# A change to a kernel

A Trainium2 kernel in Tile for eight cores. Each change is traced through the code before it is run; then its result is given, and at the end why.

## The inputs

From the reference program:

~~~python
kernel_name = 'mk_conv_preact_d2_conv_nchw64_3ab5a7'
_drawn_inputs = setup_float32
def setup_float32(seed: int = 0):
    np.random.seed(seed)
    _w = jnp.asarray
    def _rec_inputs():
        import jax
        import jax.numpy as jnp
        _gk = jax.random.key(0)
        x = -0.0002091 + 1 * jax.random.normal(jax.random.fold_in(_gk, 1), (32, 64, 112, 112), jnp.float32)
        return x
    x = _rec_inputs()
    def _L0_conv_setup():
        import jax, jax.numpy as jnp
        import numpy as np
        STRIDE = 1
        PADDING = 1
        key = jax.random.key(0)
        k1, k2 = jax.random.split(key)
        inp = jax.random.normal(k1, (32, 64, 112, 112), dtype=jnp.float32)
        fan_out = 64 * 3 * 3
        weight = jax.random.normal(k2, (64, 64, 3, 3), dtype=jnp.float32) * jnp.sqrt(2.0 / fan_out)
        alpha = jnp.ones((64, 1, 1, 1), dtype=jnp.float32)
        return {'input': inp, 'weight': weight, 'alpha': alpha}
    _L0_conv_all = _L0_conv_setup()
    _L0_conv_in = {k: v for k, v in _L0_conv_all.items() if k in ('weight', 'alpha', )}
    del _L0_conv_all
    def _L1_conv_setup():
        import jax, jax.numpy as jnp
        from jax import lax
        import numpy as np
        B, DIM, HF, H, W, P = (4, 64, 128, 256, 256, 8)
        key = jax.random.key(0)
        k0, k1, k2, k3, k4 = jax.random.split(key, 5)
        C2 = 2 * HF
        x = jax.random.normal(k0, (B, DIM, H, W), dtype=jnp.float32)
        w_in = jax.random.normal(k1, (C2, DIM), dtype=jnp.float32) * 0.05
        w_dw = jax.random.normal(k2, (C2, 1, 3, 3), dtype=jnp.float32) * 0.1
        fft_filt = 1.0 + 0.1 * jax.random.normal(k3, (C2, 1, 1, P, P // 2 + 1), dtype=jnp.float32)
        w_out = jax.random.normal(k4, (DIM, HF), dtype=jnp.float32) * 0.05
        return {'x': x, 'w_in': w_in, 'w_dw': w_dw, 'fft_filt': fft_filt, 'w_out': w_out}
    _L1_conv_all = _L1_conv_setup()
    _L1_conv_in = {k: v for k, v in _L1_conv_all.items() if k in ('w_in', 'w_dw', 'fft_filt', 'w_out', )}
    del _L1_conv_all
    return {
        "x": x,
        "L0_conv_weight": _L0_conv_in["weight"],
        "L0_conv_alpha": _L0_conv_in["alpha"],
        "L1_conv_w_in": _L1_conv_in["w_in"],
        "L1_conv_w_dw": _L1_conv_in["w_dw"],
        "L1_conv_fft_filt": _L1_conv_in["fft_filt"],
        "L1_conv_w_out": _L1_conv_in["w_out"],
    }
def setup_float32(seed=0):
    import zlib
    import numpy as np
    out = dict(_drawn_inputs(seed))
    spreads = {'L0_conv_alpha': (1.0, 0.2)}
    factors = {'L1_conv_w_in': 8.0, 'L1_conv_w_dw': 8.0, 'L1_conv_fft_filt': 8.0, 'L1_conv_w_out': 8.0}
    for name, (base, spread) in spreads.items():
        noise = np.random.default_rng([zlib.crc32(name.encode()), seed]).standard_normal(out[name].shape)
        drawn = base * np.exp(spread * noise) if base else spread * noise
        out[name] = jnp.asarray(drawn.astype(out[name].dtype))
    for name, factor in factors.items():
        out[name] = (out[name] * factor).astype(out[name].dtype)
    return out
def setup_inputs():
    return {k: jnp.asarray(v).astype(jnp.bfloat16) for k, v in setup_float32(0).items()}
~~~

## The kernel

This version passes the check below.

~~~python
from contextlib import ExitStack
import numpy as np
import ml_dtypes
import concourse.bass as bass
import concourse.tile as tile
from concourse import mybir
from concourse.libnrt import PhysicalAddress, get_dma_mask_from_physical, logical_to_physical_core_id
BF = mybir.dt.bfloat16
F32 = mybir.dt.float32
AF = mybir.ActivationFunctionType
ALU = mybir.AluOpType
AX = mybir.AxisListType
H = W = 112
HW = H * W
PH = 64
NB = 15
EPS = 1e-5
ALL = [list(range(8))]
def input_shard_spec():
    s = ("core_a", "core_b", "hbm")
    return {
        "x": (s, None, None, None),
        "L1_conv_w_dw": (s, None, None, None),
        "L1_conv_fft_filt": (s, None, None, None, None),
    }
def _cos_table():
    t = np.zeros((40, 9, 64), np.float64)
    for ky in range(8):
        for kx in range(5):
            w = (1.0 if kx in (0, 4) else 2.0) / 64.0
            for ty in range(3):
                for tx in range(3):
                    for dy in range(8):
                        for dx in range(8):
                            a = ky * (dy + ty - 1) + kx * (dx + tx - 1)
                            t[ky * 5 + kx, ty * 3 + tx, dy * 8 + dx] = w * np.cos(2 * np.pi * a / 8)
    return t
def _perm_table():
    t = np.zeros((128, 64, 128), np.float32)
    for oy in range(8):
        for ox in range(8):
            for iy in range(8):
                for ix in range(8):
                    d = ((oy + 4 - iy) % 8) * 8 + (ox + 4 - ix) % 8
                    for v in range(2):
                        t[v * 64 + d, ox * 8 + oy, v * 64 + iy * 8 + ix] = 1.0
    return t
def _group_tables():
    ab = np.zeros((128, 3, 128), np.float32)
    for m in range(128):
        for k in range(128):
            if k // 2 == m // 2:
                ab[k, 0, m] = 0.5
            for s in range(2):
                if k // 64 == s and (k % 64) // 2 == (m % 64) // 2:
                    ab[k, 1 + s, m] = 0.5
    return ab
def kernel(tc, ins, outs):
    nc = tc.nc
    out = outs[0]
    x = ins["x"]
    bf = ml_dtypes.bfloat16
    cos_np = np.repeat(_cos_table()[:, :, None, :], 2, axis=2).reshape(40, 9 * 128).astype(np.float32)
    cos_d = nc.inline_tensor(cos_np, name="cos_tab")
    perm_d = nc.inline_tensor(_perm_table().reshape(128, 64 * 128).astype(bf), name="perm_tab")
    grp_d = nc.inline_tensor(_group_tables().reshape(128, 384), name="grp_tab")
    id_d = nc.inline_tensor(np.eye(128).astype(bf), name="id_tab")
    xs = nc.dram_tensor("x1_spill", [2, 128, HW], BF)
    load = {"act": 0.0, "dve": 0.0}
    def evac(o, i, n):
        ca, cd = n * 0.84 + 60, n * 1.05 + 66
        if load["act"] + ca <= load["dve"] + cd:
            load["act"] += ca
            nc.scalar.copy(o, i)
        else:
            load["dve"] += cd
            nc.vector.tensor_copy(o, i)
    def arms():
        for arm in tc.SwitchCoreId([mybir.EngineType.Pool], n=128):
            rank = arm.logical % 8
            base = arm.logical - rank
            phys = [logical_to_physical_core_id(base + r) for r in range(8)]
            yield rank, phys, [get_dma_mask_from_physical(phys[r], phys[0]) for r in range(8)]
    def gather_store(E, p, y0, rlo, rhi):
        d = out[:, :, :, :].rearrange("(r q s) c h w -> q (s c) r (h w)", q=2, s=2)[p][:, 1:8]
        for rank, phys, masks in arms():
            if rank == 0:
                for r in range(rlo, rhi):
                    y = y0 + 8 * r
                    nc.gpsimd.dma_start(out=d[:, :, y * W:(y + 2) * W], in_=E[:, :, r - rlo, :])
    with tc.sbuf_pool(name="keep", bufs=1) as kp, tc.psum_pool(name="psum", bufs=8) as pp:
        def bank(dt=F32):
            return pp.tile([128, 512 if dt is F32 else 1024], dt, tag="ps", name="ps")
        A = kp.tile([128, 256, 104], BF, name="A")
        xn2 = [kp.tile([128, 211, PH], BF, name=f"xn2_{p}") for p in range(2)]
        ht = [kp.tile([128, 64 * 128 + 16], BF, name=f"h{k}") for k in range(2)]
        for k in range(2):
            nc.vector.memset(ht[k][:].rearrange("p (n x) -> p n x", x=16)[:, :, 0:16:15], 0.0)
        idt = kp.tile([128, 128], BF, name="idt")
        ident = idt[:]
        winT = kp.tile([128, 256], BF, name="winT")
        woutT = kp.tile([128, 64], BF, name="woutT")
        def gn_affine(pool, grp, mv2, which):
            pt = bank()
            nc.tensor.matmul(pt[:, 0:2], lhsT=grp[:, which, :], rhs=mv2[:], start=True, stop=True)
            gm = pool.tile([128, 2], F32, name="gm")
            nc.vector.tensor_copy(gm[:], pt[:, 0:2])
            m2 = pool.tile([128, 1], F32, name="m2")
            nc.vector.tensor_mul(m2[:], gm[:, 0:1], gm[:, 0:1])
            nc.vector.tensor_sub(m2[:], gm[:, 1:2], m2[:])
            nc.vector.tensor_scalar(out=m2[:], in0=m2[:], scalar1=0.0, scalar2=EPS, op0=ALU.max, op1=ALU.add)
            sb = pool.tile([128, 2], F32, name="sb")
            nc.scalar.activation(m2[:], m2[:], AF.Sqrt)
            nc.vector.reciprocal(sb[:, 0:1], m2[:])
            nc.vector.scalar_tensor_tensor(out=sb[:, 1:2], in0=gm[:, 0:1], scalar=-1.0, in1=sb[:, 0:1], op0=ALU.mult, op1=ALU.mult)
            return sb
        bands = [(p, b0, min(4, NB - b0)) for p in range(2) for b0 in range(0, NB, 4)]
        units = [(j, q) for j in range(len(bands)) for q in range(4)]
        def mix_items(u):
            j, q = units[u]
            p, b0, nr = bands[j]
            h = ht[u % 2][:, 0:8192].rearrange("p (c r s x) -> p c r s x", c=64, r=4, s=2)
            rows = [0, 2, 3][:nr - 1]
            items = []
            for r in rows:
                for xh in range(2):
                    def f(r=r, xh=xh):
                        pts = [bank(), bank()]
                        for k in range(7):
                            for s in range(2):
                                pr = slice(64 * s, 64 * s + 64)
                                nc.tensor.matmul(pts[s][:, k * 64:(k + 1) * 64],
                                                 lhsT=xn2[p][pr, (xh * 7 + k) * 15 + b0 + r:(xh * 7 + k) * 15 + b0 + r + 2, :].rearrange("p a b -> p (a b)"),
                                                 rhs=winT[pr, q * 64:(q + 1) * 64], start=True, stop=True)
                        for s in range(2):
                            evac(h[:, :, r, s, 1 + xh * 7:8 + xh * 7].rearrange("p c x -> p x c"),
                                 pts[s][:, 0:448].rearrange("p (x c) -> p x c", x=7), 448)
                        if r == 2 and xh == 1:
                            nc.gpsimd.tensor_copy(h[0:64, :, 1], h[64:128, :, 0])
                            nc.gpsimd.tensor_copy(h[64:128, :, 1], h[0:64, :, 2])
                    items.append(f)
            return items
        def prologue():
            load["act"] = load["dve"] = 0.0
            for f in mix_items(0):
                f()
            load["dve"] += 4000.0
        with tc.sbuf_pool(name="l0", bufs=2) as lp, tc.sbuf_pool(name="l0x", bufs=1) as lx, ExitStack() as stack:
            grp = lx.tile([128, 3, 128], F32, name="grp")
            wl0 = lx.tile([128, 6, 64], BF, name="wl0")
            xrs = [lx.tile([128, HW], BF, name="xr0"), None]
            Xt = [[lx.tile([128, 18, 114], BF, name=f"X{s}{k}") for k in range(2)] for s in range(2)]
            for s in range(2):
                for k in range(2):
                    nc.gpsimd.memset(Xt[s][k][:, :, 0:114:113], 0.0)
            def load_x(p):
                src = x[2 * p:2 * p + 2, :, :, :].rearrange("s c h w -> (s c) (h w)")
                for q in (0, 2, 1, 3):
                    (nc.sync if q < 2 else nc.scalar).dma_start(
                        out=xrs[p][:, q * 3136:(q + 1) * 3136], in_=src[:, q * 3136:(q + 1) * 3136])
            def stats_items(p, res):
                st = lp.tile([128, 18, 6], F32, name="st")
                ac = lp.tile([128, 2, 6], F32, name="ac")
                xr = xrs[p]
                items = []
                for j in range(18):
                    def f(j=j):
                        o = (j if j < 14 else j + 7) * 448
                        nc.vector.bn_stats(st[:, j, :], xr[:, o:o + 448])
                        if j % 2 and j < 12:
                            i = j // 2
                            o2 = (6272, 7168, 8064, 8960, 11200, 12096)[i]
                            n = (896, 896, 896, 448, 896, 448)[i]
                            junk = xn2[1][:, 130:144, :].rearrange("p a b -> p (a b)")
                            nc.scalar.activation(junk[:, 0:n], xr[:, o2:o2 + n], AF.Identity, accum_out=ac[:, 0, i:i + 1])
                            nc.scalar.activation(junk[:, 0:n], xr[:, o2:o2 + n], AF.Square, accum_out=ac[:, 1, i:i + 1])
                    items.append(f)
                def fin():
                    mv = lp.tile([128, 2], F32, name="mv")
                    nc.vector.bn_aggr(mv[:], st[:].rearrange("p a b -> p (a b)"))
                    mv2 = lp.tile([128, 2], F32, name="mv2")
                    e2 = lp.tile([128, 2], F32, name="e2")
                    nc.vector.reduce_sum(mv2[:], ac[:], axis=AX.X)
                    nc.vector.tensor_copy(e2[:, 0:1], mv[:, 0:1])
                    nc.vector.scalar_tensor_tensor(out=e2[:, 1:2], in0=mv[:, 0:1], scalar=mv[:, 0:1], in1=mv[:, 1:2], op0=ALU.mult, op1=ALU.add)
                    nc.vector.tensor_scalar(out=e2[:], in0=e2[:], scalar1=18.0 / 28, scalar2=None, op0=ALU.mult)
                    nc.vector.scalar_tensor_tensor(out=mv2[:], in0=mv2[:], scalar=1.0 / HW, in1=e2[:], op0=ALU.mult, op1=ALU.add)
                    res[p] = [gn_affine(lp, grp, mv2, 1 + s) for s in range(2)]
                items.append(fin)
                return items
            def spans(b):
                for hf in range(2):
                    f = max(0, 16 * b - 1 + hf)
                    l = min(H, 16 * b + 17 + hf)
                    yield hf, slice(64 * hf, 64 * hf + 64), f, l, f - (16 * b - 1 + hf), l - f
            nc.gpsimd.dma_start(out=idt[:], in_=id_d[:, :])
            nc.gpsimd.dma_start(out=grp[:], in_=grp_d[:, :].rearrange("p (a b) -> p a b", a=3))
            with tc.sbuf_pool(name="wprep", bufs=1) as wp:
                perm = xn2[1][:, 0:128, :].rearrange("p a b -> p (a b)").rearrange("p (o i) -> p o i", o=64)
                cosT = wp.tile([40, 9, 128], F32, name="cosT")
                sg = wp.tile([64, 64, 9], F32, name="sg")
                bw = wp.tile([64, 3, 4, 64], BF, name="bw")
                wr = wp.tile([64, 64, 9], BF, name="wr")
                al = wp.tile([64, 1], BF, name="al")
                nc.sync.dma_start(out=wr[:], in_=ins["L0_conv_weight"][:, :, :, :].rearrange("o i a b -> o i (a b)"))
                nc.sync.dma_start(out=al[:], in_=ins["L0_conv_alpha"][:, :, :, :].rearrange("o a b c -> o (a b c)"))
                ft = wp.tile([32, 40], BF, name="ft")
                nc.sync.dma_start(out=ft[:], in_=ins["L1_conv_fft_filt"][:, :, :, :, :].rearrange("c a b k l -> c (a b k l)"))
                wb = wp.tile([128, 32, 9], BF, name="wb")
                nc.sync.dma_start(out=wb[:].rearrange("p c t -> p (c t)"),
                                  in_=ins["L1_conv_w_dw"][:, :, :, :].rearrange("c a y x -> (c a y x)").partition_broadcast(128))
                nc.sync.dma_start(out=cosT[:], in_=cos_d[:, :].rearrange("k (t d) -> k t d", t=9))
                wi = wp.tile([128, 2, 2, 64], BF, name="wi")
                for r in range(2):
                    nc.sync.dma_start(out=wi[:, :, r, :], in_=ins["L1_conv_w_in"][:, :].rearrange("(t o) i -> o t i", t=2))
                wo = wp.tile([64, 128], BF, name="wo")
                nc.sync.dma_start(out=wo[:], in_=ins["L1_conv_w_out"][:, :])
                load_x(0)
                nc.gpsimd.dma_start(out=perm, in_=perm_d[:, :].rearrange("p (o i) -> p o i", o=64))
                Am = wp.tile([128, 32, 104], BF, name="Am")
                nc.gpsimd.memset(Am[:, :, 40:64], 0.0)
                alf = wp.tile([64, 1], F32, name="alf")
                nc.gpsimd.tensor_copy(alf[:], al[:])
                nc.gpsimd.tensor_scalar(out=sg[:], in0=wr[:], scalar1=0.0, scalar2=2.0, op0=ALU.is_ge, op1=ALU.mult)
                nc.gpsimd.memset(bw[:], 0.0)
                for dy in range(3):
                    nc.gpsimd.tensor_scalar(
                        out=bw[:, :, dy, :],
                        in0=sg[:, :, dy * 3:dy * 3 + 3].rearrange("o i b -> o b i"),
                        scalar1=-1.0, scalar2=alf[:, 0:1], op0=ALU.add, op1=ALU.mult)
                pt = bank(BF)
                nc.tensor.transpose(pt[0:40, 0:32], ft[:], ident[0:32, 0:32])
                ftT = wp.tile([40, 32], F32, name="ftT")
                nc.vector.tensor_copy(ftT[:], pt[0:40, 0:32])
                F = wp.tile([128, 9, 32], F32, name="F")
                pt = bank()
                for t in range(9):
                    nc.tensor.matmul(pt[:, t * 32:(t + 1) * 32], lhsT=cosT[:, t, :], rhs=ftT[:], start=True, stop=True)
                nc.vector.tensor_mul(F[:], pt[:, 0:288].rearrange("p (t c) -> p t c", t=9), wb[:].rearrange("p c t -> p t c"))
                X = wp.tile([128, 3, 5, 32], F32, name="Xs")
                Fv = F[:].rearrange("p (y x) c -> p y x c", y=3)
                nc.vector.tensor_add(X[:, :, 1, :], Fv[:, :, 0, :], Fv[:, :, 1, :])
                nc.vector.tensor_add(X[:, :, 4, :], Fv[:, :, 1, :], Fv[:, :, 2, :])
                nc.vector.tensor_add(X[:, :, 0, :], X[:, :, 1, :], Fv[:, :, 2, :])
                nc.vector.tensor_copy(X[:, :, 2, :], Fv[:, :, 0, :])
                nc.vector.tensor_copy(X[:, :, 3, :], Fv[:, :, 2, :])
                FP = wp.tile([128, 4, 5, 32], BF, name="FP")
                nc.gpsimd.memset(FP[:], 0.0)
                lo, hi = slice(0, 64), slice(64, 128)
                t01 = wp.tile([128, 5, 32], F32, name="t01")
                nc.vector.tensor_add(t01[lo], X[lo, 0], X[lo, 1])
                nc.vector.tensor_add(t01[hi], X[hi, 1], X[hi, 2])
                nc.vector.tensor_add(FP[lo, 0], t01[lo], X[lo, 2])
                nc.vector.tensor_copy(FP[lo, 1], t01[lo])
                nc.vector.tensor_copy(FP[lo, 2], X[lo, 0])
                nc.vector.tensor_copy(FP[hi, 1], X[hi, 2])
                nc.vector.tensor_copy(FP[hi, 2], t01[hi])
                nc.vector.tensor_add(FP[hi, 3], t01[hi], X[hi, 0])
                ycls = [0, 0, 0, 1, 2, 3, 3, 3]
                xcls = [{0: 0, 1: 0, 2: 0, 3: 1, 4: 2}, {3: 3, 4: 4, 5: 0, 6: 0, 7: 0}]
                work = [(s, ox) for s in range(2) for ox in sorted(xcls[s])]
                for w0 in range(0, 10, 2):
                    pt = bank()
                    for j in range(2):
                        s, ox = work[w0 + j]
                        for oy in range(8):
                            nc.tensor.matmul(pt[:, j * 256 + oy * 32:j * 256 + oy * 32 + 32], lhsT=perm[:, ox * 8 + oy, :],
                                             rhs=FP[:, ycls[oy], xcls[s][ox], :], start=True, stop=True)
                    for j in range(2):
                        s, ox = work[w0 + j]
                        nc.scalar.copy(Am[:, :, s * 40 + ox * 8:s * 40 + ox * 8 + 8],
                                       pt[:, j * 256:j * 256 + 256].rearrange("p (o c) -> p c o", o=8))
                for dx in range(3):
                    for hh in range(2):
                        pt = bank(BF)
                        nc.tensor.transpose(pt[0:128, 0:64], bw[:, dx, 2 * hh:2 * hh + 2, :].rearrange("o a b -> o (a b)"), ident[0:64, 0:64])
                        nc.scalar.copy(wl0[:, hh * 3 + dx, :], pt[0:128, 0:64])
                for t in range(2):
                    pt = bank(BF)
                    nc.tensor.transpose(pt[:, 0:128], wi[:, t].rearrange("o a b -> o (a b)"), ident)
                    nc.scalar.copy(winT[:].rearrange("p (q t c) -> p q t c", q=4, t=2)[:, :, t, :],
                                   pt[:, 0:128].rearrange("p (q c) -> p q c", q=4))
                pt = bank(BF)
                nc.tensor.transpose(pt[:, 0:64], wo[:], ident[0:64, 0:64])
                nc.scalar.copy(woutT[:], pt[:, 0:64])
                with tc.collective(replica_groups=ALL, shared_outs=[A[:]], sems=1) as ca:
                    inc = ca.remote_dma_broadcast_einops(
                        A[:].rearrange("p (r c) o -> p r (c o)", r=8), Am[:].rearrange("p c o -> p (c o)"),
                        remote_sem=ca.sems[0], repeat="R p f -> S p R f")
                    ca.wait_inc(ca.sems[0], inc, acquire=[A[:]])
                sbs = {}
                for f in stats_items(0, sbs):
                    f()
            nc.gpsimd.memset(xn2[0][:, 0:211:15, :], 0.0)
            lb = stack.enter_context(tc.sbuf_pool(name="l0b", bufs=1, reuse_waits="tile"))
            xrs[1] = lb.tile([128, HW], BF, name="xr1")
            load_x(1)
            side = []
            def norm_band(p, b):
                for s in range(2):
                    Xc, sb = Xt[s][(7 * p + b) % 2], sbs[p][s]
                    ps = slice(64 * s, 64 * s + 64)
                    for hf, pr, f, l, r0, n in spans(b):
                        eng = nc.vector if hf == 0 else nc.gpsimd
                        eng.tensor_scalar(out=Xc[pr, r0:r0 + n, 1:113],
                                          in0=xrs[p][ps, f * W:l * W].rearrange("p (r c) -> p r c", c=W),
                                          scalar1=sb[ps, 0:1], scalar2=sb[ps, 1:2], op0=ALU.mult, op1=ALU.add)
                        if r0:
                            nc.gpsimd.memset(Xc[pr, 0:r0, 1:113], 0.0)
                        if r0 + n < 18:
                            nc.gpsimd.memset(Xc[pr, r0 + n:18, 1:113], 0.0)
            def conv_band(p, b, acc):
                xr = xrs[p]
                y0 = 16 * b
                for g2 in range(2):
                    for g in range(2):
                        pt = bank()
                        r = g2 * 8 + g * 4
                        for k in range(6):
                            hh, dx = k // 3, k % 3
                            for s in range(2):
                                nc.tensor.matmul(pt[64 * s:64 * s + 64, 0:448], lhsT=wl0[:, k, :],
                                                 rhs=Xt[s][(7 * p + b) % 2][:, r + 2 * hh:r + 2 * hh + 4, dx:dx + 112],
                                                 start=(k == 0), stop=(k == 5))
                        o = (y0 + r) * W
                        nc.vector.tensor_add(xr[:, o:o + 448], pt[:, 0:448], xr[:, o:o + 448])
                        if side:
                            side.pop(0)()
                    o = (y0 + g2 * 8) * W
                    junk = xn2[1][:, 130:144, :].rearrange("p a b -> p (a b)")
                    i = 2 * b + g2
                    nc.scalar.activation(junk[:, 0:896], xr[:, o:o + 896], AF.Identity, accum_out=acc[:, 0, i:i + 1])
                    nc.scalar.activation(junk[:, 0:896], xr[:, o:o + 896], AF.Square, accum_out=acc[:, 1, i:i + 1])
                o = y0 * W
                nc.sync.dma_start(out=xs[p, :, o:o + 1792], in_=xr[:, o:o + 1792])
            def norm2_items(p, acc):
                got = {}
                def fin():
                    sm = lp.tile([128, 2], F32, name="sm")
                    nc.vector.reduce_sum(sm[:], acc[:], axis=AX.X)
                    nc.vector.tensor_scalar(out=sm[:], in0=sm[:], scalar1=1.0 / HW, scalar2=None, op0=ALU.mult)
                    got["sb"] = gn_affine(lp, grp, sm, 0)
                items = [fin]
                for py in range(14):
                    def f(py=py):
                        sb = got["sb"]
                        nc.vector.tensor_scalar(
                            out=xn2[p][:, 0:210, :].rearrange("p (x q) (y c) -> p x q y c", q=15, c=8)[:, :, 1 + py],
                            in0=xrs[p][:, py * 896:(py + 1) * 896].rearrange("p (y x c) -> p x y c", y=8, c=8),
                            scalar1=sb[:, 0:1], scalar2=sb[:, 1:2], op0=ALU.mult, op1=ALU.add)
                    items.append(f)
                return items
            side += stats_items(1, sbs)
            accs = [lp.tile([128, 2, 14], F32, name=f"acc{p}") for p in range(2)]
            seq = [(p, b) for p in range(2) for b in range(7)]
            norm_band(0, 0)
            for i, (p, b) in enumerate(seq):
                if i + 1 < 14:
                    norm_band(*seq[i + 1])
                conv_band(p, b, accs[p])
                if b == 6:
                    while side:
                        side.pop(0)()
                    side += norm2_items(p, accs[p])
            side.insert(1, lambda: nc.gpsimd.memset(xn2[1][:, 0:211:15, :], 0.0))
            prologue()
            while side:
                side.pop(0)()
        with (
            tc.sbuf_pool(name="l1h", bufs=1, reuse_waits="tile") as hp,
            tc.sbuf_pool(name="l1e", bufs=2, reuse_waits="tile") as ep,
            tc.sbuf_pool(name="l1g", bufs=2, reuse_waits="tile") as gg,
            tc.sbuf_pool(name="l1", bufs=2, reuse_waits="tile") as gp,
        ):
            land = [hp.tile([128, 7, 4, 2 * W], BF, name=f"land{k}") for k in range(2)]
            gts = {}
            def conv_items(u):
                j, q = units[u]
                p, b0, nr = bands[j]
                M = 32 * nr
                h = ht[u % 2]
                if q == 0:
                    gts[j] = gg.tile([128, PH, 128], BF, name="g")
                g = gts[j]
                items = []
                for c0 in range(0, 32, 8):
                    def f(c0=c0):
                        pts = [bank(), bank()]
                        for half in range(2):
                            for c in range(8):
                                ch = half * 128 + q * 32 + c0 + c
                                o = (half * 32 + c0 + c) * 128
                                nc.tensor.matmul(pts[half][0:M, c * 64:c * 64 + 64], lhsT=h[:, o:o + M], rhs=A[:, ch, 0:64],
                                                 start=True, stop=False)
                                nc.tensor.matmul(pts[half][0:M, c * 64 + 24:c * 64 + 64], lhsT=h[:, o + 1:o + 1 + M], rhs=A[:, ch, 64:104],
                                                 start=False, stop=True)
                        ge = ep.tile([128, 512], BF, name="ge")
                        nc.scalar.activation(ge[0:M, :], pts[0][0:M, :], AF.Gelu)
                        load["act"] += 512 * 0.84 + 60
                        load["dve"] += 512 * 1.05 + 66
                        cx = q * 32 + c0
                        nc.vector.tensor_mul(g[0:M, :, cx:cx + 8].rearrange("p o c -> p c o"),
                                             pts[1][0:M, :].rearrange("p (c o) -> p c o", o=PH),
                                             ge[0:M, :].rearrange("p (c o) -> p c o", o=PH))
                    items.append(f)
                return items
            def tail_part(j, q):
                p, b0, nr = bands[j]
                g = gts[j]
                M = 32 * nr
                rlo = 1 if b0 == 0 and q < 2 else 0
                rhi = nr - 1 if b0 + nr == NB and q >= 2 else nr
                y0 = 8 * b0 - 4 + 2 * q
                ref = {}
                def fetch():
                    ot = ref["ot"] = gp.tile([128, 4, 2 * W], BF, name="ot", bufs=4)
                    for r in range(rlo, rhi):
                        y = y0 + 8 * r
                        nc.sync.dma_start(out=ot[:, r, :], in_=xs[p, :, y * W:(y + 2) * W])
                def trans():
                    ref["gT"] = []
                    for i in range(2):
                        gT = gp.tile([128, 8, 128], BF, name="gT")
                        ref["gT"].append(gT)
                        pt = bank(BF)
                        for ox in range(8):
                            nc.tensor.transpose(pt[:, ox * 128:ox * 128 + M], g[0:M, ox * 8 + 2 * q + i, :], ident[0:M, 0:M])
                        nc.vector.tensor_copy(gT[:, :, 0:M], pt[:, :].rearrange("p (a b) -> p a b", b=128)[:, :, 0:M])
                        load["dve"] += 1024 * 0.53 + 66
                def proj():
                    ot = ref["ot"]
                    for i in range(2):
                        po = bank()
                        n = rhi - rlo
                        gv = ref["gT"][i][:].rearrange("p a (r s x) -> p s r x a", s=2, x=16)
                        for s in range(2):
                            nc.tensor.matmul(po[64 * s:64 * s + 64, 0:n * 120], lhsT=woutT[:],
                                             rhs=gv[:, s, rlo:rhi, 0:NB, :], start=True, stop=True)
                        ov = ot[:, rlo:rhi, i * W:i * W + W]
                        nc.vector.tensor_add(ov, po[:, 0:n * 120].rearrange("p (r w) -> p r w", w=120)[:, :, 4:116], ov)
                        load["dve"] += 448 * 1.05 + 66
                    send(p, y0, rlo, rhi, ot)
                return fetch, trans, proj
            sent = []
            def send(p, y0, rlo, rhi, ot):
                k = len(sent) % 2
                n = rhi - rlo
                sent.append((land[k], p, y0, rlo, rhi))
                with tc.collective(replica_groups=ALL, shared_outs=[land[k][:]], sems=1, stream=k, alternate_barrier_sems=True) as cc:
                    for rank, phys, masks in arms():
                        if rank:
                            t = PhysicalAddress.from_phys(phys[0])
                            cc.remote_dma(land[k][:, rank - 1, 0:n, :], ot[:, rlo:rhi, :], remote_sem=cc.sems[0],
                                          pid=t.pnc, routing_id=t.rid, dma_engine_mask=masks[rank])
                        else:
                            cc.wait_entry_barrier(synchronizes=[])
                            d = out[2 * p:2 * p + 2, :, :, :].rearrange("s c h w -> (s c) (h w)")
                            for r in range(rlo, rhi):
                                y = y0 + 8 * r
                                nc.gpsimd.dma_start(out=d[:, y * W:(y + 2) * W], in_=ot[:, r, :])
                            cc.wait_inc(cc.sems[0], sum(m.bit_count() for m in masks[1:]), acquire=[land[k][:]])
                if len(sent) > 1:
                    gather_store(*sent[-2])
            for u in range(len(units)):
                j, q = units[u]
                mi = mix_items(u + 1) if u + 1 < len(units) else []
                ci = conv_items(u)
                fe = tr = pj = None
                if j > 0:
                    fe, tr, pj = tail_part(j - 1, q)
                    fe()
                ci[0]()
                for f in mi[0:2]:
                    f()
                ci[1]()
                if tr:
                    tr()
                for f in mi[2:4]:
                    f()
                ci[2]()
                if pj:
                    pj()
                for f in mi[4:]:
                    f()
                ci[3]()
            parts = [tail_part(len(bands) - 1, q) for q in range(4)]
            for fe, tr, pj in parts:
                fe()
            parts[0][1]()
            for q in range(4):
                parts[q][2]()
                if q < 3:
                    parts[q + 1][1]()
            gather_store(*sent[-1])
~~~

## The check

Each version is built for the chip and then run in the instruction-level simulator with its race detector on. The run must end, and the outputs must be finite and agree with the reference within bounds. A version can fail by a data race, a semaphore race, a deadlock, NaN or inf, wrong values, a read of memory that it has not written, or a refusal by the build. The simulator fills memory that was never written with NaN and refuses most reads of bytes that still belong to an earlier tile. Tile gives a tile its slot at its first write; tiles of one tag take their slots in the order in which the code first writes them, while other ready work may be reordered; a deadlock over slots is found when the kernel is built.

## Change 1, to the kernel above

~~~diff
--- before.py
+++ after.py
@@ -81,13 +81,13 @@
             base = arm.logical - rank
             phys = [logical_to_physical_core_id(base + r) for r in range(8)]
             yield rank, phys, [get_dma_mask_from_physical(phys[r], phys[0]) for r in range(8)]
-    def gather_store(E, p, y0, rlo, rhi):
+    def gather_store(E, p, y0, n):
         d = out[:, :, :, :].rearrange("(r q s) c h w -> q (s c) r (h w)", q=2, s=2)[p][:, 1:8]
         for rank, phys, masks in arms():
             if rank == 0:
-                for r in range(rlo, rhi):
+                for r in range(n):
                     y = y0 + 8 * r
-                    nc.gpsimd.dma_start(out=d[:, :, y * W:(y + 2) * W], in_=E[:, :, r - rlo, :])
+                    nc.gpsimd.dma_start(out=d[:, :, y * W:(y + 4) * W], in_=E[:, :, r, :])
     with tc.sbuf_pool(name="keep", bufs=1) as kp, tc.psum_pool(name="psum", bufs=8) as pp:
         def bank(dt=F32):
             return pp.tile([128, 512 if dt is F32 else 1024], dt, tag="ps", name="ps")
@@ -136,8 +136,9 @@
                             evac(h[:, :, r, s, 1 + xh * 7:8 + xh * 7].rearrange("p c x -> p x c"),
                                  pts[s][:, 0:448].rearrange("p (x c) -> p x c", x=7), 448)
                         if r == 2 and xh == 1:
-                            nc.gpsimd.tensor_copy(h[0:64, :, 1], h[64:128, :, 0])
-                            nc.gpsimd.tensor_copy(h[64:128, :, 1], h[0:64, :, 2])
+                            nc.vector.tensor_copy(h[0:64, :, 1], h[64:128, :, 0])
+                            nc.vector.tensor_copy(h[64:128, :, 1], h[0:64, :, 2])
+                            load["dve"] += 1200
                     items.append(f)
             return items
         def prologue():
@@ -372,7 +373,7 @@
             tc.sbuf_pool(name="l1g", bufs=2, reuse_waits="tile") as gg,
             tc.sbuf_pool(name="l1", bufs=2, reuse_waits="tile") as gp,
         ):
-            land = [hp.tile([128, 7, 4, 2 * W], BF, name=f"land{k}") for k in range(2)]
+            land = [hp.tile([128, 7, 2, 4 * W], BF, name=f"land{k}") for k in range(2)]
             gts = {}
             def conv_items(u):
                 j, q = units[u]
@@ -404,60 +405,66 @@
                                              ge[0:M, :].rearrange("p (c o) -> p c o", o=PH))
                     items.append(f)
                 return items
+            gTs = {}
             def tail_part(j, q):
                 p, b0, nr = bands[j]
                 g = gts[j]
                 M = 32 * nr
-                rlo = 1 if b0 == 0 and q < 2 else 0
-                rhi = nr - 1 if b0 + nr == NB and q >= 2 else nr
-                y0 = 8 * b0 - 4 + 2 * q
+                hf, rp = q // 2, q % 2
+                rlo = max(2 * rp, 1 if b0 == 0 and hf == 0 else 0)
+                rhi = min(2 * rp + 2, nr - 1 if b0 + nr == NB and hf == 1 else nr)
+                n = rhi - rlo
+                y0 = 8 * (b0 + rlo) - 4 + 4 * hf
                 ref = {}
                 def fetch():
-                    ot = ref["ot"] = gp.tile([128, 4, 2 * W], BF, name="ot", bufs=4)
-                    for r in range(rlo, rhi):
+                    if n <= 0:
+                        return
+                    ot = ref["ot"] = gp.tile([128, 2, 4 * W], BF, name="ot")
+                    for r in range(n):
                         y = y0 + 8 * r
-                        nc.sync.dma_start(out=ot[:, r, :], in_=xs[p, :, y * W:(y + 2) * W])
+                        nc.sync.dma_start(out=ot[:, r, :], in_=xs[p, :, y * W:(y + 4) * W])
                 def trans():
-                    ref["gT"] = []
-                    for i in range(2):
-                        gT = gp.tile([128, 8, 128], BF, name="gT")
-                        ref["gT"].append(gT)
+                    if rp:
+                        return
+                    gT = gTs[j, hf] = gp.tile([128, 4, 8, 128], BF, name="gT", bufs=1)
+                    for i in range(4):
                         pt = bank(BF)
                         for ox in range(8):
-                            nc.tensor.transpose(pt[:, ox * 128:ox * 128 + M], g[0:M, ox * 8 + 2 * q + i, :], ident[0:M, 0:M])
-                        nc.vector.tensor_copy(gT[:, :, 0:M], pt[:, :].rearrange("p (a b) -> p a b", b=128)[:, :, 0:M])
+                            nc.tensor.transpose(pt[:, ox * 128:ox * 128 + M], g[0:M, ox * 8 + 4 * hf + i, :], ident[0:M, 0:M])
+                        nc.vector.tensor_copy(gT[:, i, :, 0:M], pt[:, :].rearrange("p (a b) -> p a b", b=128)[:, :, 0:M])
                         load["dve"] += 1024 * 0.53 + 66
                 def proj():
+                    if n <= 0:
+                        return
                     ot = ref["ot"]
-                    for i in range(2):
+                    gv = gTs[j, hf][:].rearrange("p i a (r s x) -> p i s r x a", s=2, x=16)
+                    for i0 in range(0, 4, 2):
                         po = bank()
-                        n = rhi - rlo
-                        gv = ref["gT"][i][:].rearrange("p a (r s x) -> p s r x a", s=2, x=16)
-                        for s in range(2):
-                            nc.tensor.matmul(po[64 * s:64 * s + 64, 0:n * 120], lhsT=woutT[:],
-                                             rhs=gv[:, s, rlo:rhi, 0:NB, :], start=True, stop=True)
-                        ov = ot[:, rlo:rhi, i * W:i * W + W]
-                        nc.vector.tensor_add(ov, po[:, 0:n * 120].rearrange("p (r w) -> p r w", w=120)[:, :, 4:116], ov)
+                        for i in range(2):
+                            for s in range(2):
+                                nc.tensor.matmul(po[64 * s:64 * s + 64, i * n * 120:(i + 1) * n * 120], lhsT=woutT[:],
+                                                 rhs=gv[:, i0 + i, s, rlo:rhi, 0:NB, :], start=True, stop=True)
+                        ov = ot[:, 0:n, i0 * W:(i0 + 2) * W].rearrange("p r (i w) -> p i r w", i=2)
+                        nc.vector.tensor_add(ov, po[:, 0:2 * n * 120].rearrange("p (i r w) -> p i r w", i=2, w=120)[:, :, :, 4:116], ov)
                         load["dve"] += 448 * 1.05 + 66
-                    send(p, y0, rlo, rhi, ot)
+                    send(p, y0, n, ot)
                 return fetch, trans, proj
             sent = []
-            def send(p, y0, rlo, rhi, ot):
+            def send(p, y0, n, ot):
                 k = len(sent) % 2
-                n = rhi - rlo
-                sent.append((land[k], p, y0, rlo, rhi))
+                sent.append((land[k], p, y0, n))
                 with tc.collective(replica_groups=ALL, shared_outs=[land[k][:]], sems=1, stream=k, alternate_barrier_sems=True) as cc:
                     for rank, phys, masks in arms():
                         if rank:
                             t = PhysicalAddress.from_phys(phys[0])
-                            cc.remote_dma(land[k][:, rank - 1, 0:n, :], ot[:, rlo:rhi, :], remote_sem=cc.sems[0],
+                            cc.remote_dma(land[k][:, rank - 1, 0:n, :], ot[:, 0:n, :], remote_sem=cc.sems[0],
                                           pid=t.pnc, routing_id=t.rid, dma_engine_mask=masks[rank])
                         else:
                             cc.wait_entry_barrier(synchronizes=[])
                             d = out[2 * p:2 * p + 2, :, :, :].rearrange("s c h w -> (s c) (h w)")
-                            for r in range(rlo, rhi):
+                            for r in range(n):
                                 y = y0 + 8 * r
-                                nc.gpsimd.dma_start(out=d[:, y * W:(y + 2) * W], in_=ot[:, r, :])
+                                nc.gpsimd.dma_start(out=d[:, y * W:(y + 4) * W], in_=ot[:, r, :])
                             cc.wait_inc(cc.sems[0], sum(m.bit_count() for m in masks[1:]), acquire=[land[k][:]])
                 if len(sent) > 1:
                     gather_store(*sent[-2])
@@ -486,9 +493,7 @@
             parts = [tail_part(len(bands) - 1, q) for q in range(4)]
             for fe, tr, pj in parts:
                 fe()
-            parts[0][1]()
-            for q in range(4):
-                parts[q][2]()
-                if q < 3:
-                    parts[q + 1][1]()
+            for fe, tr, pj in parts:
+                tr()
+                pj()
             gather_store(*sent[-1])
~~~

### Trace

**1. The hunks in order.**
- `gather_store` takes `n` instead of `rlo, rhi`, and stores four image rows per block from `E[:, :, r, :]`.
- The two copies inside `h` move from `nc.gpsimd` to `nc.vector`, with a load figure.
- `land` becomes `[128, 7, 2, 4 * W]`.
- `tail_part` splits as `hf, rp`. `ot` is `[128, 2, 4 * W]` with the pool's 2 slots instead of 4. `gT` is `[128, 4, 8, 128]` with 1 slot, kept in `gTs`. `po` takes two `i` values per bank.
- `send` uses `n`; the semaphores and streams keep their form.
- The final loop runs `tr(); pj()` in order after all four `fe()`.

**2. Row arithmetic.** Block b covers rows 8b-4 to 8b+3, and `hf` chooses four of them. With b0=0:
- q=0: rlo=max(0,1)=1, rhi=2, n=1, y0=8-4=4, rows 4..7.
- q=1: rlo=2, rhi=4, n=2, y0=12, rows 12..15 and 20..23.
- q=2: rlo=0, rhi=2, y0=0, rows 0..3 and 8..11.
- q=3: y0=16, rows 16..19 and 24..27.

Middle band b0=4, q=0: y0=28, rows 28..31 and 36..39. Last band b0=12, nr=3:
- q=0: n=2, y0=92, rows 92..95 and 100..103.
- q=1: rhi=min(4,3)=3, n=1, y0=108, rows 108..111.
- q=2: rhi=min(2,2)=2, y0=96, rows 96..99 and 104..107.
- q=3: rlo=2, rhi=2, n=0.

Rows 88..91 come from b0=8, hf=1. Every row 0..111 is stored once.

**3. Does n=0 leave a hole?** `fetch` and `proj` return on `n <= 0`, and `trans` returns because rp=1. No `send` occurs, so `sent` does not grow and `k = len(sent) % 2` still alternates. All cores trace the same counts.

**4. The copies on the Vector engine.** `nc.vector.tensor_copy(h[0:64, :, 1], h[64:128, :, 0])` has one SBUF input starting at 64 and an output starting at 0. `norm_band` already runs such a shift on `nc.vector` for s=1, hf=0. The Trainium skill's Vector page names a hang for an instruction with two SBUF tensor inputs in different quadrants; this has one. Source and destination are distinct r indices. The sources were written by `evac` for r=0 and r=2, both xh, before the copies in program order, and Tile tracks these accesses. The padding columns 0 and 15 come from the early `memset`. The second copy reads `h[0:64, :, 2]`, which the first does not touch. For nr=3, rows are [0, 2], so the trigger r==2 still occurs.

**5. Which `gT` does rp=1 read?** For q=0 `trans` stores `gTs[j, 0]` and fills i=0..3 from `g[0:M, ox * 8 + 4 * hf + i, :]`. q=1 reads the same key one unit later; q=2 writes `gTs[j, 1]`, and q=3 reads it. Columns written are 0:M with M=32·nr. Reads reach rhi ≤ nr, and x 0:15 lies inside each 16. So no unwritten byte is read. With one slot, the new `gT` waits for q=1's matmuls, which precede it in the code and need nothing from it. In the last loop the order is tr0, pj0, pj1, tr2, pj2: the same shape.

**6. Can the PSUM layout of `po` go wrong?** With n=2, i=0 takes columns 0:240 and i=1 takes 240:480, below 512. With n=1 they are 0:120 and 120:240. Each matmul is a complete group, `start=True, stop=True`. The PSUM page says that a start clears the bits of the whole bank on its quadrants but not the data, so the i=1 matmul does not disturb i=0's finished values. The reading add comes after all four and depends on them. Column order is r, x, a, so w = 8x + a, cropped by `4:116` as the 8b-4 origin requires.

**7. Is the add's operand legal?** `ov` has free dimensions i=2, r=n, w=112, three in all, and `po`'s view matches. The skill's scalar-operand page calls the tensor-tensor layout three 3-D patterns; dim 0 carries partitions separately, as the SBUF page says, so three free dimensions fit. One input is in PSUM and one in SBUF. Output and `in1` are the same elements, exactly overlapping. The matmul's moving operand has r, x, a, also three.

**8. Does `ot` with two slots deadlock?** In the main loop one `ot` is fetched and sent per unit, so unit u waits for u-2's release. At the end three `ot` tiles are fetched (q=0,1,2) before any `pj`. The third's first write waits until q=0's tile is released, after `send` 0. `send` 0 needs `trans` 0, `proj` 0 and `ot` 0, none of which needs `ot` 2. The third fetch is the last item of its tag and the last on the sync queue. Ready work may pass it in scheduling, so no cycle appears. PSUM is no trap either: `po` for q=2 is first written after earlier banks in the code, and those banks drain without it.

**9. Is `ot` overwritten while a remote write still reads it?** Reuse distance falls from 4 sends to 2. The lines show `cc.remote_dma(..., ot[:, 0:n, :], ...)` as an access of the tile, and a Tile release depends on all accessors. How the sender's completion is recorded is not in the printed lines; the older four-slot form needed that same record in order to recycle its slots.

**10. `land` reuse and counts.** Each send alternates `land[0]` and `land[1]`; `gather_store(*sent[-2])` reads the other one before its next send. `E[:, :, r, :]` is [128,7,448], and `d` gives [128,7,448]. Only r<n is read, which is what senders wrote at `0:n`. The wait total is a sum of mask bits, independent of shape. The final `gather_store(*sent[-1])` covers the last.

**11. Space, in bytes per partition.**
- keep: A 53248, xn2 54016, ht 32832, idt 256, winT 512, woutT 128; sum 140992.
- last phase: land 2×12544=25088, ge 2048, g 32768, ot 2×1792=3584, gT 8192.

The total is 212672. The older total was 212160 (ot 7168, gT 4096), so growth is 512. Against 208 KiB = 212992, 320 remain. All sizes are multiples of 32, so padding adds nothing. The skill gives the limit only as about 208 KiB, and any small builder constant is not in the printed lines; this margin is thin.

**12. Weighing.** No certain fault turned up. Residual risks are the 320-byte margin, which would be a refusal, and the sender-side reuse of `ot`. The riskiest new access is the third `ot` fetch into q=0's slot; the release that depends on every accessor of that tile closes it. The forecast is that the version will pass.

Verdict before the run: it passes the check (chance of passing: 80 in 100).

### Result

The version passed the check.

## Why change 1 passed

A near version was refused by the build:

~~~text
ValueError: Not enough space for pool "l1" with 15 kb per partition, max_allocated=0 in MemoryType.SB. There was 11.65625 kb per partition left
Pool allocated at kernel.py:433
~~~

From that version to this one:

~~~diff
--- before.py
+++ after.py
@@ -420,5 +420,5 @@
                     if n <= 0:
                         return
-                    ot = ref["ot"] = gp.tile([128, 2, 4 * W], BF, name="ot", bufs=4)
+                    ot = ref["ot"] = gp.tile([128, 2, 4 * W], BF, name="ot")
                     for r in range(n):
                         y = y0 + 8 * r
~~~

SBUF space is where the change could most easily have broken, and the slot count of `ot` keeps it right. In bytes per partition, `gT` at `[128, 4, 8, 128]` with `bufs=1` takes 8192, and one `ot` of `[128, 2, 4 * W]` takes 1792.

The near version wrote `bufs=4` on `ot`: 7168 + 8192 = 15360, the "15 kb" of the message. It had 11.65625 kb left, or 11936 bytes. Without `bufs=4` the pool's `bufs=2` holds: 3584 + 8192 = 11776, which fits with 160 bytes spare. The before kernel also had four `ot` slots, but its two `gT` slots took 4096, so `l1` needed 11264.

The deciding rule is the message's: a pool must fit in what the earlier pools leave. The skill's SBUF page gives about 208 KiB usable, not the exact remainder.

Halving the slots does not deadlock. At the end three `ot` tiles are fetched before any `pj()`. The third waits for the first tile's release, and that tile's `trans`, `proj` and `send` need nothing from the third. The build and the simulator accepted it; a chip was not run.

The trace in hindsight. The forecast was right. Step 11 decided it: its tile sum of 212672 recounts correctly.

- Step 11's "320 remain" is false. The other pools take 200896 and the message leaves 11936, so 212832 was available and 160 remain. The step took the skill's approximate 208 KiB and said that a builder constant was unseen.
- Step 8's "one `ot` is fetched and sent per unit" is false. Units with `j` equal to 0 fetch none, and the empty part (`b0` 12, `q` 3) fetches and sends none. Its argument that no cycle forms stands.

Step 9 left the sender's completion record to unprinted lines. The pass settles the space and slot doubts, and shows no race there in the simulator.

To carry over. When a change enlarges one tile in a nearly full SBUF, multiply every tile by its slot count, and where slots are cut to pay for it, check that no fetch issued ahead needs a slot whose release depends on that fetch.
